# A change to a kernel

A Trainium2 kernel in raw Bass. Each change is traced through the code before it is run; then its result is given, and at the end why.

## The inputs

From the reference program:

~~~python
kernel_name = 'mk_flamingo_gated_d1_seqx_r8_6bb5d5'
~~~

The reference program's inputs, by name, type and shape:

~~~text
x: float32 [64, 128, 128]
ctx_1024: float32 [64, 77, 128]
mask_1x1xSxS2_ik0: int32 [1, 1, 128, 77]
g_xattn: float32 [1]
g_ffn: float32 [1]
L0_xattn_Wq: float32 [8, 8]
L0_xattn_Wk: float32 [8, 8]
L0_xattn_Wv: float32 [8, 8]
L0_xattn_Wo: float32 [128, 128]
L0_xattn_bo: float32 [128]
L0_ffn_shared_w1: float32 [256, 128]
L0_ffn_shared_w2: float32 [128, 256]
L0_ffn_expert_w1: float32 [8, 256, 128]
L0_ffn_expert_w2: float32 [8, 128, 256]
L0_ffn_router_w: float32 [8, 128]
L0_ffn_ln_gamma: float32 [128]
L0_ffn_ln_beta: float32 [128]
~~~

## The kernel

This version passes the check below. Parts that the changes do not touch are left out, as marked.

~~~python
import numpy as np
import concourse.bass as bass
from concourse import mybir
from contextlib import ExitStack
FP32 = mybir.dt.float32
BF16 = mybir.dt.bfloat16
I32 = mybir.dt.int32
FP32R = mybir.dt.float32r
ALU = mybir.AluOpType
ACT = mybir.ActivationFunctionType
AX = mybir.AxisListType
P = 128
B, SQ, D = 64, 128, 128
SK = 77
H = 16
HD = D // H
GH = 4
G = H // GH
GR = P // G
GK = GH * SK
SP = SK + 1
CH = 3
CR = GH * SP // CH
PIECES = 6
QB = 4
NQ = B // QB
XC = 8
E, F = 8, 256
FB = F // P
NE = E + 1
EPS = 1e-5
TOKENS = B * SQ
REGION = TOKENS + P
ROW = D + 4
NT = -(-(TOKENS // P + E - 1) // 12) * 12
LG = 384
PARTS = 3
MR = P - SK
PAYS = 4
SLOTS = 6
NG = NT // 2 // SLOTS
MASKED = -1e20
BANK = 512
def ge(eng, sem, value):
    if not isinstance(value, int) or value > 0:
        eng.wait_ge(sem, value)
def build(nc, A):
    ctx = ExitStack()
    with ctx:
        def sb(name, shape, dt=FP32):
            return ctx.enter_context(nc.sbuf_tensor(name, shape, dt))
        def sem(name):
            return ctx.enter_context(nc.semaphore(name))
        PS = ctx.enter_context(nc.psum_tensor("PS", [P, 8, BANK], FP32))
        X = sb("X", [P, B, D])
        ctxq = sb("ctxq", [CR, 2, QB, CH, D])
        own = sb("own", [CR, CH, GR])
        ident = sb("ident", [P, P])
        identb = sb("identb", [P, P], BF16)
        ones = sb("ones", [P, P])
        headsel = sb("headsel", [P, H, HD])
# ... lines 62 to 66 left out
        seen = sb("seen", [P, 1])
        moving = sb("moving", [P, P], BF16)
        wq8 = sb("wq8", [P, HD])
        wk8 = sb("wk8", [P, HD])
# ... lines 71 to 76 left out
        MT = sb("MT", [P, P])
        WVO = sb("WVO", [P, D])
# ... lines 79 to 81 left out
        tgf = sb("tgf", [P, 1])
        bo = sb("bo", [P, D])
        gamma = sb("gamma", [P, 1])
        beta = sb("beta", [P, 1])
# ... lines 86 to 93 left out
        rw = sb("rw", [E, D])
        carrier = sb("carrier", [P, 1])
        act_carrier = sb("act_carrier", [P, 1])
        RWT = sb("RWT", [P, E])
        st = sb("st", [P, B, 6])
        mv = sb("mv", [P, B, 2])
        ve = sb("ve", [P, B])
        sd = sb("sd", [P, B])
        rstd = sb("rstd", [P, B])
        nmr = sb("nmr", [P, B])
        xn = sb("xn", [P, QB, D])
        hx = sb("hx", [P, QB, D])
        bo_part = sb("bo_part", [P, 3, D], BF16)
        bo_rest = sb("bo_rest", [P, D])
        bo3 = sb("bo3", [P, D], BF16)
        xT = sb("xT", [P, 2, QB * P])
        ctxp = sb("ctxp", [SK, QB, D])
        ctxT = sb("ctxT", [P, QB * SK])
        kp = sb("kp", [P, QB, SK])
        kbd = sb("kbd", [P, 2, QB, GH, SP])
        vm = sb("vm", [CR, 2, CH, G, GR])
        nm = sb("nm", [P, 2, H])
        nm_rest = sb("nm_rest", [P, H])
        nm3 = sb("nm3", [P, PARTS * H], BF16)
        shared = sb("shared", [P, 2 * G * CH * P])
        PT = shared[0:CR, :].rearrange("p (s g c) -> p s g c", s=2, g=G)
        rinv = sb("rinv", [P, P])
        oT = sb("oT", [P, P])
        lg = sb("lg", [P, B, E])
        lmax = sb("lmax", [P, B])
# ... lines 124 to 137 left out
        trib = sb("trib", [P, P], BF16)
        onesb = sb("onesb", [P, P], BF16)
        eqb = sb("eqb", [P, B, E], BF16)
        region0 = sb("region0", [P, NE])
# ... lines 142 to 170 left out
        rest = sb("rest", [P, 2 * P])
        hpart = sb("hpart", [P, 2, 3, 2 * P], BF16)
        x_in = [sem(f"x_in{c}") for c in range(XC)]
        qk_in, w_in, ffw_in = sem("qk_in"), sem("w_in"), sem("ffw_in")
        masks_early, qk_ready, MT_psum, MT_copied = (sem(x) for x in ("masks_early", "qk_ready", "MT_psum", "MT_copied"))
        pairs_ready, lists_ready = sem("pairs_ready"), sem("lists_ready")
        ctx_in = [sem("ctx_in0"), sem("ctx_in1")]
        ctx_zeroed = sem("ctx_zeroed")
        pool_c, dve_c = sem("pool_step"), sem("dve_step")
        consts_ready, var_ready, sd_ready, stats_ready = (sem(x) for x in ("consts_ready", "var_ready", "sd_ready", "stats_ready"))
        tanh_ready, bd_ready, wo_psum, wo_copied = (sem(x) for x in ("tanh_ready", "bd_ready", "wo_psum", "wo_copied"))
        wvo_psum, quantised, wT_psum, wT_copied = (sem(x) for x in ("wvo_psum", "quantised", "wT_psum", "wT_copied"))
        bo_ready, top_ready, gexp_ready = (sem(x) for x in ("bo_ready", "top_ready", "gexp_ready"))
        xn_ready, vm_ready = sem("xn_ready"), sem("vm_ready")
        xT_psum, xT_copied = sem("xT_psum"), sem("xT_copied")
        ctxT_psum, ctxT_copied, ctxp_in = sem("ctxT_psum"), sem("ctxT_copied"), sem("ctxp_in")
        kp_psum, kp_copied, kbd_ready = sem("kp_psum"), sem("kp_copied"), sem("kbd_ready")
        maskpad_ready = sem("maskpad_ready")
        maskT_psum, maskT_copied = sem("maskT_psum"), sem("maskT_copied")
        scores_ready, max_ready = sem("scores_ready"), sem("max_ready")
        split_step, nm_split = sem("split_step"), sem("nm_split")
        nmT_psum, moving_ready = sem("nmT_psum"), sem("moving_ready")
        shifted, exp_done = sem("shifted"), sem("exp_done")
        pv_done, o_ready, proj_done, x1_done = sem("pv_done"), sem("o_ready"), sem("proj_done"), sem("x1_done")
        x1_stats, rinv_done = sem("x1_stats"), sem("rinv_done")
        h_ready, hT_psum, hT_copied, logits_done = sem("h_ready"), sem("hT_psum"), sem("hT_copied"), sem("logits_done")
        aggregated, logits_kept = sem("aggregated"), sem("logits_kept")
        root_step = sem("root_step")
        eq_ready, ranks_psum, pos_ready, tables_ready = (sem(x) for x in ("eq_ready", "ranks_psum", "pos_ready", "tables_ready"))
        pay_ready = sem("pay_ready")
        rw_psum, rw_copied = sem("rw_psum"), sem("rw_copied")
        sorted_out = [sem(f"sorted_out{k}") for k in range(PAYS)]
        pads_out, carried, act_carried = sem("pads_out"), sem("carried"), sem("act_carried")
        tile_in = [sem(f"tile_in{k}") for k in range(SLOTS)]
        xh_ready, tileT_psum, tileT_copied, h_part, split_done = (sem(x) for x in ("xh_ready", "tileT_psum", "tileT_copied", "h_part", "split_done"))
        zs_psum, zr_psum, silu_done, y_psum, y_sum, res_ready = (sem(x) for x in ("zs_psum", "zr_psum", "silu_done", "y_psum", "y_sum", "res_ready"))
        out_done = [sem(f"out_done{k}") for k in range(SLOTS)]
        block = ctx.enter_context(nc.Block())
        N_W = 8
        FIRST = B // XC
        @block.sync
        def _(sp):
            def load_x(c):
                n = B // XC
                sp.dma_start(X[:, c * n:(c + 1) * n, :],
                             A["x"][c * n:(c + 1) * n].rearrange("b q d -> q b d")).then_inc(x_in[c], 16)
            def load_ctx(q, s):
                ge(sp, vm_ready, QB * (q - 1))
                for i in range(GH):
                    row, end = i * SP, i * SP + SK
                    while row < end:
                        c = row // CR
                        stop = min(end, (c + 1) * CR)
                        k = row - i * SP
                        sp.dma_start(ctxq[row - c * CR:stop - c * CR, s, :, c, :],
                                     A["ctx"][bass.ds(q * QB, QB), k:k + stop - row].rearrange("b k d -> k b d")).then_inc(ctx_in[s], 16)
                        row = stop
            def load_ctxp(q):
                ge(sp, ctxT_psum, q)
                sp.dma_start(ctxp[:], A["ctx"][q * QB:(q + 1) * QB].rearrange("b k d -> k b d")).then_inc(ctxp_in, 16)
            load_x(0)
# ... lines 232 to 256 left out
            sp.wait_ge(pads_out, 16 * NE)
            def group(g, first=False):
                for k in range(SLOTS):
                    if not first:
                        sp.wait_ge(out_done[k], 32 * g)
                    for a in range(2):
                        row = sp.value_load(tile_row[0:1, bass.ds((g * SLOTS + k) * 2 + a, 1)], min_val=0, max_val=E * REGION)
                        sp.dma_start(tin[:, k, a, :], A["rows"][bass.ds(row, P), :]).then_inc(tile_in[k], 16)
# ... lines 265 to 270 left out
        def _(pool):
            n = [0]
            def step(ins):
                n[0] += 1
                ins.then_inc(pool_c, 1)
                pool.wait_ge(pool_c, n[0])
            def band(t, pattern, base_lo, base_hi, cm):
                step(nc.gpsimd.affine_select(out=t, in_=t, compare_op=ALU.is_ge, fill=0.0, base=base_lo,
                                             pattern=pattern, channel_multiplier=cm))
                step(nc.gpsimd.affine_select(out=t, in_=t, compare_op=ALU.is_ge, fill=0.0, base=base_hi,
                                             pattern=[[-s, c] for s, c in pattern], channel_multiplier=-cm))
# ... lines 282 to 302 left out
            def expand_keys(b):
                q, j = b // QB, b % QB
                pool.wait_ge(kp_copied, q + 1)
                ge(pool, shifted, 2 * (b - 2 * QB) + 2)
                nc.gpsimd.tensor_tensor(kbd[:, q % 2, j, :, 0:SK], kp[:, j].unsqueeze(1).broadcast_to([P, GH, SK]),
                                        rowsel[:].unsqueeze(2).broadcast_to([P, GH, SK]), ALU.mult).then_inc(kbd_ready, 1)
# ... lines 309 to 312 left out
            step(nc.gpsimd.affine_select(out=pairs, in_=pairs, compare_op=ALU.not_equal, fill=1.0,
                                         base=-MR, pattern=[[0, H], [-1, SK]], channel_multiplier=1))
            for part_ in range(PARTS):
                step(nc.gpsimd.affine_select(out=pairs, in_=pairs, compare_op=ALU.not_equal, fill=1.0,
                                             base=-part_ * H, pattern=[[-1, H], [0, SK]], channel_multiplier=1))
            pool.sem_inc(pairs_ready, 1)
            def build_lists():
                step(nc.gpsimd.affine_select(out=trib[:], in_=onesb[:], compare_op=ALU.is_ge, fill=0.0, base=-1,
                                             pattern=[[1, P]], channel_multiplier=-1))
                for i in range(E):
                    step(nc.gpsimd.memset(rank[:, i:i + 1], float(E - i)))
                for i in range(NE):
                    step(nc.gpsimd.memset(region0[:, i:i + 1], float(i * REGION)))
                step(nc.gpsimd.iota(num_i[:], pattern=[[1, NT]], base=0, channel_multiplier=0))
                step(nc.gpsimd.tensor_copy(num[:], num_i[:]))
                step(nc.gpsimd.iota(tok_i[:], pattern=[[SQ, B]], base=0, channel_multiplier=1))
                step(nc.gpsimd.memset(padding[:], 0.0))
                step(nc.gpsimd.memset(padding[:, ROW - 1:ROW].bitcast(I32), TOKENS))
                pool.sem_inc(lists_ready, 1)
            def two_heads(t, chunk, group_):
                return bass.AP(t.tensor, t.offset, [list(t.ap[0]), [chunk + HD, CH], [group_, G], [1, 2 * HD]])
            def make_vm(b):
                q, j = b // QB, b % QB
                if j == 0:
                    pool.wait_ge(ctx_in[q % 2], 16 * PIECES * (q // 2 + 1))
                ge(pool, pv_done, b - 1)
                nc.gpsimd.tensor_tensor(two_heads(vm[:, b % 2], P, GR), two_heads(ctxq[:, q % 2, j], D, GR),
                                        two_heads(own[:], GR, 0), ALU.mult).then_inc(vm_ready, 1)
            def split_max(b):
                pool.wait_ge(max_ready, 2 * b + 2)
                ge(pool, nmT_psum, b)
                nc.gpsimd.tensor_copy(nm3[:, 0:H], nm[:, b % 2]).then_inc(split_step, 1)
                pool.wait_ge(split_step, 3 * b + 1)
                nc.gpsimd.tensor_tensor(nm_rest[:], nm[:, b % 2], nm3[:, 0:H], ALU.subtract).then_inc(split_step, 1)
                pool.wait_ge(split_step, 3 * b + 2)
                nc.gpsimd.tensor_copy(nm3[:, H:2 * H], nm_rest[:]).then_inc(split_step, 1)
                pool.wait_ge(split_step, 3 * b + 3)
                nc.gpsimd.tensor_tensor(nm3[:, 2 * H:3 * H], nm_rest[:], nm3[:, H:2 * H], ALU.subtract).then_inc(nm_split, 1)
            def root(q, part_):
                of = slice(q * QB, (q + 1) * QB)
                if part_ == 0:
                    pool.wait_ge(aggregated, QB * (q + 1))
                for k, (to, in0, in1, op) in enumerate((
                        (veq[:], mv[:, of, 1], var_scale[:], ALU.mult), (veq[:], veq[:], var_add[:], ALU.add),
                        (invq[:], veq[:], mhalf[:], ALU.pow), (sdq[:], invq[:], invq[:], ALU.mult),
                        (sdq[:], sdq[:], veq[:], ALU.mult), (sdq[:], sdq[:], mhalf[:], ALU.mult),
                        (sdq[:], sdq[:], threehalf[:], ALU.add), (rstd[:, of], invq[:], sdq[:], ALU.mult),
                        (nmr[:, of], mv[:, of, 0], rstd[:, of], ALU.mult), (nmr[:, of], nmr[:, of], minus[:], ALU.mult))):
                    if (k >= 4) == part_:
                        nc.gpsimd.tensor_tensor(to, in0, in1, op).then_inc(root_step, 1)
                        pool.wait_ge(root_step, 10 * q + k + 1)
            for b in range(B):
                q, j = b // QB, b % QB
                if j == 1 and q >= 2:
                    root(q - 2, 1)
                if b >= 1:
                    make_vm(b - 1)
                if j >= 1 and q + 1 < NQ:
                    expand_keys(b + QB - 1)
                if j == 0 and q >= 1:
                    expand_keys(b + QB - 1)
                if j == 0 and q >= 2:
                    root(q - 2, 0)
                split_max(b)
                if b == 0:
                    build_lists()
            make_vm(B - 1)
            for q in (NQ - 2, NQ - 1):
                root(q, 0)
                root(q, 1)
            def carry(n):
                pool.wait_ge(carried, n + 1)
                nc.gpsimd.tensor_tensor(carrier[:], rank[:, 0:1], rank[:, 0:1], ALU.add).then_inc(carried, 1)
            nc.gpsimd.memset(carrier[:], 0.0).then_inc(carried, 1)
            def row_of(idx):
                return bass.IndirectOffsetOnAxis(ap=idx.bitcast(mybir.dt.uint32), axis=0)
            def sort_quad(q, s):
                pool.wait_ge(pay_ready, q + 1)
                carry(q)
                for j in range(QB):
                    nc.gpsimd.indirect_dma_start(out=A["rows"][:, :], out_offset=row_of(pay_i[:, s, j:j + 1]),
                                                 in_=pay[:, s, j, :], in_offset=None).then_inc(sorted_out[s], 16)
            with pool.Fori(0, NQ // PAYS) as i4:
                for s in range(PAYS):
                    sort_quad(PAYS * i4 + s, s)
            def group(g):
                for k in range(SLOTS):
                    pool.wait_ge(res_ready, g * SLOTS + k + 1)
                    carry(NQ + g * SLOTS + k)
                    for a in range(2):
                        nc.gpsimd.indirect_dma_start(out=A["out"].rearrange("b q d -> (b q) d"),
                                                     out_offset=row_of(tin[:, k, a, ROW - 1:ROW]),
                                                     in_=res[:, k, a, :], in_offset=None,
                                                     bounds_check=TOKENS - 1, oob_is_err=False).then_inc(out_done[k], 16)
            with pool.Fori(0, NG) as gi:
                group(gi)
        @block.vector
        def _(dve):
            n = [0]
            def step(ins, signal=None):
                if signal is not None:
                    ins.then_inc(signal, 1)
                    dve.wait_ge(signal, 1)
                    return
                n[0] += 1
                ins.then_inc(dve_c, 1)
                dve.wait_ge(dve_c, n[0])
            def gather_stats(lo, hi):
                for b in range(lo, hi):
                    if b % (B // XC) == 0:
                        dve.wait_ge(x_in[b // (B // XC)], 16)
                    ins = nc.vector.bn_stats(st[:, b, :], X[:, b, :])
                step(ins)
                for b in range(lo, hi):
                    ins = nc.vector.bn_aggr(mv[:, b, :], st[:, b, :])
                step(ins)
            def add_eps(of, nth):
                nc.vector.tensor_scalar(ve[:, of], mv[:, of, 1], EPS, None, ALU.add).then_inc(var_ready, 1)
                dve.wait_ge(var_ready, nth)
            def scales(of, nth):
                dve.wait_ge(sd_ready, nth)
                step(nc.vector.reciprocal(rstd[:, of], sd[:, of]))
                step(nc.vector.tensor_tensor(sd[:, of], rstd[:, of], rstd[:, of], ALU.mult))
                step(nc.vector.tensor_tensor(sd[:, of], sd[:, of], ve[:, of], ALU.mult))
                step(nc.vector.tensor_scalar(sd[:, of], sd[:, of], -0.5, 1.5, ALU.mult, ALU.add))
                step(nc.vector.tensor_tensor(rstd[:, of], rstd[:, of], sd[:, of], ALU.mult))
                step(nc.vector.tensor_scalar(rstd[:, of], rstd[:, of], seen[:], None, ALU.mult))
                nc.vector.scalar_tensor_tensor(nmr[:, of], mv[:, of, 0], -1.0, rstd[:, of], ALU.mult, ALU.mult).then_inc(stats_ready, 1)
                dve.wait_ge(stats_ready, nth)
# ... lines 442 to 449 left out
            step(nc.vector.tensor_reduce(seen[:], maskneg[:, 0], AX.X, ALU.max))
            step(nc.vector.tensor_scalar(seen[:], seen[:], 0.0, None, ALU.is_equal))
            gather_stats(0, FIRST)
            add_eps(slice(0, FIRST), 1)
            dve.wait_ge(MT_psum, 1)
            step(nc.vector.tensor_copy(MT[:], PS[:, 1, 0:P]), MT_copied)
            scales(slice(0, FIRST), 1)
            dve.wait_ge(w_in, 16 * N_W)
            step(nc.vector.tensor_tensor(wv_bd[:], wv8[:].unsqueeze(1).broadcast_to([P, H, HD]), headsel[:], ALU.mult))
            dve.wait_ge(tanh_ready, 1)
            step(nc.vector.tensor_scalar(bo[:], bo[:], tgx[:], None, ALU.mult), bd_ready)
            dve.wait_ge(wo_psum, 1)
            step(nc.vector.tensor_copy(woT[:], PS[:, 0, 0:P]), wo_copied)
            dve.wait_ge(wvo_psum, 1)
            step(nc.vector.tensor_scalar(WVO[:], PS[:, 0, 0:D], tgx[:], None, ALU.mult))
            dve.wait_ge(rw_psum, 1)
            step(nc.vector.tensor_copy(RWT[:], PS[:, 4, 0:E]), rw_copied)
            def split_bias():
                step(nc.vector.tensor_copy(bo_part[:, 0], bo[:]))
                step(nc.vector.tensor_tensor(bo_rest[:], bo[:], bo_part[:, 0], ALU.subtract))
                step(nc.vector.tensor_copy(bo_part[:, 1], bo_rest[:]))
                step(nc.vector.tensor_tensor(bo_rest[:], bo_rest[:], bo_part[:, 1], ALU.subtract))
                step(nc.vector.tensor_copy(bo_part[:, 2], bo_rest[:]))
                step(nc.vector.tensor_scalar(bo3[:], bo_part[:, 0], ident[:, 0:1], None, ALU.mult))
                step(nc.vector.scalar_tensor_tensor(bo3[:], bo_part[:, 1], ident[:, 1:2], bo3[:], ALU.mult, ALU.add))
                step(nc.vector.scalar_tensor_tensor(bo3[:], bo_part[:, 2], ident[:, 2:3], bo3[:], ALU.mult, ALU.add), bo_ready)
            split_bias()
            def take_max(b, u):
                dve.wait_ge(scores_ready, 2 * b + u + 1)
                ge(dve, nm_split, b - 1)
                nc.vector.tensor_reduce(nm[:, b % 2, 2 * u * GH:2 * (u + 1) * GH].rearrange("p (g i) -> p g i", g=2),
                                        PS[:, 0:2, 0:GK].rearrange("p g (i k) -> p g i k", k=SK),
                                        AX.X, ALU.max, negate=True).then_inc(max_ready, 1)
            def normalise(b):
                dve.wait_ge(pv_done, b + 1)
                nc.vector.reciprocal(rinv[:], PS[:, 7, P:2 * P]).then_inc(rinv_done, 1)
                dve.wait_ge(rinv_done, b + 1)
                ge(dve, proj_done, b)
                nc.vector.tensor_tensor(oT[:], PS[:, 7, 0:P], rinv[:], ALU.mult).then_inc(o_ready, 1)
            def residual(b):
                dve.wait_ge(proj_done, b + 1)
                xb = X[:, bass.ds(b, 1), :].squeeze(1)
                nc.vector.tensor_tensor(xb, xb, PS[:, 7, 2 * P:3 * P], ALU.add).then_inc(x1_done, 1)
                dve.wait_ge(x1_done, b + 1)
                nc.vector.bn_stats(st[:, bass.ds(b, 1), :].squeeze(1), xb).then_inc(x1_stats, 1)
            def aggregate(b):
                dve.wait_ge(x1_stats, b + 1)
                nc.vector.bn_aggr(mv[:, b, :], st[:, b, :]).then_inc(aggregated, 1)
            def keep_logits(q, quads=1):
                nc.vector.tensor_copy(lg[:, q * QB:(q + quads) * QB, :],
                                      PS[:, 7, LG:LG + quads * QB * E].rearrange("p (b e) -> p b e", e=E)).then_inc(logits_kept, 1)
            for t in range(B + 3):
                if t < B:
                    take_max(t, 0)
# ... lines 504 to 519 left out
            def route(part_):
# ... lines 521 to 524 left out
                step(nc.vector.tensor_reduce(lmax[:, half_], l, AX.X, ALU.max))
                step(nc.vector.tensor_tensor(l, l, lmax[:, half_].unsqueeze(2).broadcast_to(shape), ALU.subtract))
                step(nc.vector.tensor_scalar(q_, l, 0.0, None, ALU.is_equal))
                step(nc.vector.tensor_tensor(q_, q_, rank[:].unsqueeze(1).broadcast_to(shape), ALU.mult))
                step(nc.vector.tensor_reduce(best[:, half_], q_, AX.X, ALU.max))
                nc.vector.tensor_tensor(q_, q_, best[:, half_].unsqueeze(2).broadcast_to(shape), ALU.is_equal).then_inc(top_ready, 1)
                dve.wait_ge(top_ready, part_ + 1)
                nc.vector.tensor_copy(eqb[:, half_], q_).then_inc(eq_ready, 1)
                dve.wait_ge(ranks_psum, part_ + 1)
# ... lines 534 to 549 left out
                step(nc.vector.tensor_copy(pos_i[:, half_], pos[:, half_]))
                dve.wait_ge(gexp_ready, part_ + 1)
                step(nc.vector.tensor_reduce(topp[:, half_], gate[:, half_], AX.X, ALU.add))
                nc.vector.reciprocal(topp[:, half_], topp[:, half_]).then_inc(pos_ready, 1)
# ... lines 554 to 592 left out
            step(nc.vector.tensor_scalar(wabs2[:], wabs2[:], tgf[:], None, ALU.mult))
            def quantise(w, s, hh, nh, neg, signal=None):
                shape = list(w.shape)
                step(nc.vector.tensor_tensor(neg, w, nh.broadcast_to(shape), ALU.is_lt))
                step(nc.vector.tensor_tensor(w, w, hh.broadcast_to(shape), ALU.is_gt))
                step(nc.vector.tensor_tensor(w, w, neg, ALU.subtract))
                if s is not None:
                    step(nc.vector.tensor_tensor(w, w, s.broadcast_to(shape), ALU.mult), signal)
# ... lines 601 to 607 left out
            def normalise_tile(g, k):
                n = g * SLOTS + k
                dve.wait_ge(tile_in[k], 32 * (g + 1))
                ge(dve, tileT_psum, n - 1)
                for a in range(2):
                    ins = nc.vector.tensor_scalar(xh[:, k % 2, a], tin[:, k, a, 0:D], tin[:, k, a, D:D + 1],
                                                  tin[:, k, a, D + 1:D + 2], ALU.mult, ALU.add)
                ins.then_inc(xh_ready, 1)
# ... lines 616 to 628 left out
            def combine(g, k):
                n = g * SLOTS + k
                dve.wait_ge(y_psum, n + 1)
                y = PS[:, 4 + k % 2, :].rearrange("p (a w d) -> p a w d", a=2, w=2)
                nc.vector.tensor_tensor(res[:, k], tin[:, k, :, 0:D], y[:, :, 0], ALU.add).then_inc(y_sum, 1)
                dve.wait_ge(y_sum, n + 1)
                for a in range(2):
                    ins = nc.vector.scalar_tensor_tensor(res[:, k, a], y[:, a, 1], tin[:, k, a, D + 2:D + 3], res[:, k, a],
                                                         ALU.mult, ALU.add)
                ins.then_inc(res_ready, 1)
            normalise_tile(0, 0)
            normalise_tile(0, 1)
            split(0, 0)
            def group(g, first=False, last=False):
                for k in range(SLOTS):
                    if k < SLOTS - 2:
# ... lines 645 to 661 left out
        def _(act):
# ... lines 663 to 669 left out
            act.dma_start(gf[:], A["g_f"].unsqueeze(0).broadcast_to([P, 1])).then_inc(w_in, 16)
            act.dma_start(bo[:], A["bo"].unsqueeze(0).broadcast_to([P, D])).then_inc(w_in, 16)
            act.dma_start(gamma[:], A["gamma"].unsqueeze(1)).then_inc(w_in, 16)
            act.dma_start(beta[:], A["beta"].unsqueeze(1)).then_inc(w_in, 16)
            act.dma_start(rw[:], A["rw"][:, :]).then_inc(w_in, 16)
            def roots_of(of, nth):
                act.wait_ge(var_ready, nth)
                nc.scalar.activation(sd[:, of], ve[:, of], ACT.Sqrt).then_inc(sd_ready, 1)
            roots_of(slice(0, FIRST), 1)
            def normalised(to, b):
                return nc.scalar.activation(to[:, b % QB, :], X[:, b, :], ACT.Identity, bias=nmr[:, b:b + 1], scale=rstd[:, b:b + 1])
            def make_xn(q, pair):
                if q == 2:
                    act.wait_ge(stats_ready, 2)
                if pair == 0:
                    ge(act, xT_psum, q)
                normalised(xn, QB * q + 2 * pair)
                ins = normalised(xn, QB * q + 2 * pair + 1)
                if pair == 1:
                    ins.then_inc(xn_ready, 1)
            def make_h(q, pair):
                if pair == 0:
                    act.wait_ge(root_step, 10 * q + 10)
                    ge(act, hT_psum, q)
                normalised(hx, QB * q + 2 * pair)
                ins = normalised(hx, QB * q + 2 * pair + 1)
                if pair == 1:
                    ins.then_inc(h_ready, 1)
            def copy_h(q):
                act.wait_ge(hT_psum, q + 1)
                nc.scalar.activation(hq[:], PS[:, 6, :], ACT.Identity,
                                     bias=beta[:], scale=gamma[:]).then_inc(hT_copied, 1)
            def copy_xT(q):
                act.wait_ge(xT_psum, q + 1)
                ge(act, shifted, 2 * QB * (q - 1))
                nc.scalar.copy(xT[:, q % 2], PS[:, 6, :]).then_inc(xT_copied, 1)
            def copy_ctxT(q):
                act.wait_ge(ctxT_psum, q + 1)
                nc.scalar.copy(ctxT[:], PS[:, 6, 0:QB * SK]).then_inc(ctxT_copied, 1)
            def copy_kp(q):
                act.wait_ge(kp_psum, q + 1)
                ge(act, kbd_ready, QB * q)
                nc.scalar.copy(kp[:].rearrange("p j k -> p (j k)"), PS[:, 6, 0:QB * SK]).then_inc(kp_copied, 1)
            def copy_max(b):
                act.wait_ge(nmT_psum, b + 1)
                ge(act, shifted, 2 * b)
                nc.scalar.copy(moving[0:PARTS * H, :], PS[0:PARTS * H, 6, 0:P]).then_inc(moving_ready, 1)
            def exps(b, u):
                act.wait_ge(shifted, 2 * b + 2 - u)
                ge(act, pv_done, b - 1)
                nc.scalar.activation(PT[:, b % 2, 2 * u:2 * u + 2, :], PS[0:CR, 2 + 2 * u:4 + 2 * u, 0:CH * P], ACT.Exp,
                                     scale=float(1.0 / np.sqrt(HD))).then_inc(exp_done, 1)
            copy_ctxT(0)
            copy_kp(0)
            act.wait_ge(stats_ready, 1)
            make_xn(0, 0)
            make_xn(0, 1)
            act.wait_ge(maskT_psum, 1)
            nc.scalar.copy(moving[:], PS[:, 5, 0:P]).then_inc(maskT_copied, 1)
            act.wait_ge(maskT_copied, 1)
            copy_xT(0)
            act.wait_ge(w_in, 16 * N_W)
            nc.scalar.activation(tgx[:], gx[:], ACT.Tanh)
            nc.scalar.activation(tgf[:], gf[:], ACT.Tanh).then_inc(tanh_ready, 1)
            nc.scalar.copy(act_carrier[:], gx[:]).then_inc(act_carried, 1)
            copy_ctxT(1)
            make_xn(1, 0)
# ... lines 737 to 766 left out
            def fill_pay(q, s):
                quad_ = slice(q * QB, (q + 1) * QB) if isinstance(q, int) else bass.ds(q * QB, QB)
                nc.scalar.copy(pay[:, s, :, 0:D], X[:, quad_, :])
                for col, t in ((0, rstd), (1, nmr), (2, topp)):
                    nc.scalar.copy(pay[:, s, :, D + col:D + col + 1], t[:, quad_].unsqueeze(2))
                nc.scalar.copy(pay[:, s, :, D + 3:ROW].bitcast(I32), tok_i[:, quad_].unsqueeze(2))
                nc.scalar.copy(pay_i[:, s], pos_i[:, quad_]).then_inc(pay_ready, 1)
            def exp_logits(part_):
                half_ = slice(part_ * B // 2, (part_ + 1) * B // 2)
                act.wait_ge(top_ready, part_ + 1)
                nc.scalar.activation(gate[:, half_], lg[:, half_], ACT.Exp).then_inc(gexp_ready, 1)
            exp_logits(0)
            act.wait_ge(pos_ready, 1)
# ... lines 780 to 787 left out
            with act.Fori(0, NQ // PAYS - 2) as i4:
                for s in range(PAYS):
                    act.wait_ge(sorted_out[s], 16 * QB * (i4 + 2))
                    act.wait_ge(act_carried, PAYS * i4 + s + 1)
                    nc.scalar.copy(act_carrier[:], gx[:]).then_inc(act_carried, 1)
                    fill_pay(PAYS * (i4 + 2) + s, s)
            def copy_tileT(g, k):
                n = g * SLOTS + k
                act.wait_ge(tileT_psum, n + 1)
                ge(act, split_done, n - 1)
                nc.scalar.activation(hT[:, k % 2], PS[:, 6, 0:2 * P], ACT.Identity,
                                     bias=beta[:], scale=gamma[:]).then_inc(tileT_copied, 1)
# ... lines 800 to 815 left out
            copy_tileT(0, 0)
            def group(g, last=False):
                experts = nc.values_load_multi_w_load_instructions(
                    tile_e[0:1, bass.ds(2 * SLOTS * g, 2 * SLOTS)], engines=[mybir.EngineType.Activation], min_val=0, max_val=E - 1,
                    skip_runtime_bounds_check_because="tile_e is a count of 0 or more, kept to E - 1 by a minimum")[1]
                for k in range(SLOTS):
                    if k < SLOTS - 1:
                        copy_tileT(g, k + 1)
                    elif not last:
                        copy_tileT(g + 1, 0)
                    silus(g, k, experts[2 * k:2 * k + 2])
# ... lines 827 to 831 left out
        def _(pe):
            def keep_busy(n):
                for _ in range(n):
                    nc.tensor.matmul(PS[:, 3, :], onesb[:], onesb[:].unsqueeze(1).broadcast_to([P, BANK // P, P]),
                                     start=True, stop=True)
# ... lines 837 to 839 left out
            nc.tensor.matmul(PS[:, 1, 0:P], wk_bd[:].rearrange("p h d -> p (h d)"),
                             wq_bd[:].rearrange("p h d -> p (h d)"), start=True, stop=True).then_inc(MT_psum, 1)
            def transpose_x(q):
                pe.wait_ge(xn_ready, q + 1)
                for j in range(QB):
                    ins = nc.tensor.transpose(PS[:, 6, j * P:(j + 1) * P], xn[:, j, :], ident[:])
                ins.then_inc(xT_psum, 1)
            def transpose_ctx(q):
                pe.wait_ge(ctxp_in, 16 * (q + 1))
                for j in range(QB):
                    ins = nc.tensor.transpose(PS[:, 6, j * SK:(j + 1) * SK], ctxp[:, j, :], ident[0:SK, 0:SK])
                ins.then_inc(ctxT_psum, 1)
            def project_keys(q):
                pe.wait_ge(ctxT_copied, q + 1)
                nc.tensor.matmul(PS[:, 6, 0:QB * SK], MT[:], ctxT[:], start=True, stop=True).then_inc(kp_psum, 1)
            def put_mask(b, u):
                ge(pe, max_ready, 2 * b + u)
                for v in range(2):
                    nc.tensor.matmul(PS[:, v, 0:GK], identb[:], maskneg[:].rearrange("p i k -> p (i k)"),
                                     start=True, stop=False)
            def scores(b, u):
                q, j = b // QB, b % QB
                if u == 0:
                    if j == 0:
                        pe.wait_ge(xT_copied, q + 1)
                    pe.wait_ge(kbd_ready, b + 1)
                for v in range(2):
                    g = 2 * u + v
                    r = slice(g * GR, (g + 1) * GR)
                    ins = nc.tensor.matmul(PS[:, v, 0:GK].rearrange("p (i k) -> p i k", k=SK), xT[r, q % 2, j * P:(j + 1) * P],
                                           kbd[r, q % 2, j, :, 0:SK], start=False, stop=True, tile_position=(g * GR, 0))
                ins.then_inc(scores_ready, 1)
            def transpose_max(b):
                pe.wait_ge(nm_split, b + 1)
                misc_free(b)
                nc.tensor.matmul(PS[0:PARTS * H, 6, 0:P], nm3[:], identb[:], start=True, stop=True).then_inc(nmT_psum, 1)
            def scores_of_pairs(b, u):
                q, j = b // QB, b % QB
                ge(pe, exp_done, 2 * b - u)
                for c in range(CH):
                    for g in (2 * u, 2 * u + 1):
                        r = slice(g * GR, (g + 1) * GR)
                        nc.tensor.matmul(PS[0:CR, 2 + g, c * P:(c + 1) * P],
                                         kbd[r, q % 2, j].rearrange("p i k -> p (i k)")[:, c * CR:(c + 1) * CR],
                                         xT[r, q % 2, j * P:(j + 1) * P], start=c == 0, stop=False,
                                         tile_position=(g * GR, 0), skip_group_check=True)
            def shift(b, u):
                pe.wait_ge(moving_ready, b + 1)
                if b == 0:
                    pe.wait_ge(pairs_ready, 1)
                    pe.wait_ge(maskT_copied, 1)
                for g in (2 * u, 2 * u + 1):
                    for c in range(CH):
                        ins = nc.tensor.matmul(PS[0:CR, 2 + g, c * P:(c + 1) * P],
                                               pairsel[:, g].rearrange("p i k -> p (i k)")[:, c * CR:(c + 1) * CR],
                                               moving[:], start=False, stop=c == CH - 1, skip_group_check=True)
                ins.then_inc(shifted, 1)
            def weigh(b):
                pe.wait_ge(exp_done, 2 * b + 2)
                ge(pe, o_ready, b)
                ge(pe, x1_done, b)
                for w, col in ((own[:], P), (vm[:, b % 2], 0)):
                    if col == 0:
                        pe.wait_ge(vm_ready, b + 1)
                    for c in range(CH):
                        for g in range(G):
                            ins = nc.tensor.matmul(PS[g * GR:(g + 1) * GR, 7, col:col + P], w[:, c, :] if col else w[:, c, g, :],
                                                   PT[:, b % 2, g, c * P:(c + 1) * P], start=c == 0, stop=c == CH - 1,
                                                   tile_position=(0, g * GR))
                ins.then_inc(pv_done, 1)
            def project(b, logits_of=None):
                pe.wait_ge(o_ready, b + 1)
                ge(pe, x1_done, b)
                if b == 0:
                    pe.wait_ge(bo_ready, 1)
                nc.tensor.matmul(PS[:, 7, 2 * P:2 * P + D], oT[:], WVO[:], start=True, stop=False)
                ins = nc.tensor.matmul(PS[:, 7, 2 * P:2 * P + D], onesb[:], bo3[:], start=False, stop=True)
                if logits_of is not None:
                    ins = logits()
                ins.then_inc(proj_done, 1)
            def transpose_h(q):
                pe.wait_ge(h_ready, q + 1)
                for j in range(QB):
                    ins = nc.tensor.transpose(PS[:, 6, j * P:(j + 1) * P], hx[:, j, :], ident[:])
                ins.then_inc(hT_psum, 1)
            def logits(slot=0):
                for j in range(QB):
                    ins = nc.tensor.matmul(PS[:, 7, LG + (slot * QB + j) * E:LG + (slot * QB + j + 1) * E],
                                           hq[:, j * P:(j + 1) * P], RWT[:], start=True, stop=True)
                return ins
            def misc_free(b):
                q, j = b // QB, b % QB
                if j == 0 and q + 1 < NQ:
                    pe.wait_ge(kp_copied, q + 2)
                if j == 1 and q + 1 < NQ:
                    pe.wait_ge(xT_copied, q + 2)
                if j == 2 and q + 2 < NQ:
                    pe.wait_ge(ctxT_copied, q + 3)
                if j == 3 and q >= 2:
                    pe.wait_ge(hT_copied, q - 1)
            def misc(b):
                q, j = b // QB, b % QB
                ge(pe, moving_ready, b)
                if j == 0 and q + 1 < NQ:
                    project_keys(q + 1)
                if j == 1 and q + 1 < NQ:
                    transpose_x(q + 1)
                if j == 2 and q + 2 < NQ:
                    transpose_ctx(q + 2)
                if j == 3 and q >= 2:
                    transpose_h(q - 2)
            pe.wait_ge(maskpad_ready, 1)
            nc.tensor.matmul(PS[:, 5, 0:P], maskpad[:], identb[:], start=True, stop=True).then_inc(maskT_psum, 1)
            transpose_ctx(0)
            pe.wait_ge(MT_copied, 1)
# ... lines 955 to 958 left out
            keep_busy(4)
            pe.wait_ge(bd_ready, 1)
            nc.tensor.transpose(PS[:, 0, 0:P], wo_sb[:], ident[:]).then_inc(wo_psum, 1)
            pe.wait_ge(wo_copied, 1)
            nc.tensor.matmul(PS[:, 0, 0:P], wv_bd[:].rearrange("p h d -> p (h d)"), woT[:],
                             start=True, stop=True).then_inc(wvo_psum, 1)
            nc.tensor.transpose(PS[:, 4, 0:E], rw[:], ident[0:E, 0:E]).then_inc(rw_psum, 1)
            pe.wait_ge(rw_copied, 1)
            pe.wait_ge(xT_copied, 1)
# ... lines 968 to 970 left out
            for t in range(B + 3):
# ... lines 972 to 977 left out
                if t >= 3:
                    project(t - 3, t // QB - 3 if t % QB == 2 and 3 <= t // QB < NQ else None)
                if t < B:
                    misc(t)
                    put_mask(t, 1)
                if 1 <= t < B + 1:
                    shift(t - 1, 1)
                if t < B:
                    scores(t, 1)
                if 1 <= t < B + 1:
                    scores_of_pairs(t - 1, 0)
                if 2 <= t < B + 2:
                    weigh(t - 2)
                if 1 <= t < B + 1:
                    shift(t - 1, 0)
            pe.wait_ge(x1_done, B)
            logits(0)
            for q, slot in ((NQ - 2, 1), (NQ - 1, 2)):
                transpose_h(q)
                pe.wait_ge(hT_copied, q + 1)
                ins = logits(slot)
            ins.then_inc(logits_done, 1)
            for part_ in range(2):
                half_ = eqb[:, part_ * B // 2:(part_ + 1) * B // 2].rearrange("p b e -> p (b e)")
                pe.wait_ge(eq_ready, part_ + 1)
                nc.tensor.matmul(PS[:, 2 * part_, 0:B // 2 * E], trib[:], half_, start=True, stop=True)
                nc.tensor.matmul(PS[:, 2 * part_ + 1, 0:B // 2 * E], onesb[:], half_, start=True, stop=True).then_inc(ranks_psum, 1)
            pe.wait_ge(quantised, 1)
            for e in range(NE):
                if e >= 2:
                    pe.wait_ge(wT_copied, e - 1)
                for f in range(FB):
                    nc.tensor.transpose(PS[:, 2 * (e % 2), f * P:(f + 1) * P], w1n[:, e, f, :], ident[:])
                for f in range(FB):
                    ins = nc.tensor.transpose(PS[:, 2 * (e % 2) + 1, f * P:(f + 1) * P],
                                              w2n[:, e, f * P:(f + 1) * P], ident[:])
                ins.then_inc(wT_psum, 1)
            def load_experts(first_tile, n):
                return nc.values_load_multi_w_load_instructions(
                    tile_e[0:1, bass.ds(first_tile, n)], engines=[mybir.EngineType.PE], min_val=0, max_val=E - 1,
                    skip_runtime_bounds_check_because="tile_e is a count of 0 or more, kept to E - 1 by a minimum")[1]
            def transpose_tile(g, k):
                n = g * SLOTS + k
                pe.wait_ge(xh_ready, n + 1)
                ge(pe, tileT_copied, n)
                for a in range(2):
                    ins = nc.tensor.transpose(PS[:, 6, a * P:(a + 1) * P], xh[:, k % 2, a], ident[:])
                ins.then_inc(tileT_psum, 1)
            def first_layer(g, k, experts):
                n = g * SLOTS + k
                s = k % 2
                pe.wait_ge(split_done, n + 1)
                ge(pe, silu_done, n - 1)
                for f in range(FB):
                    for h in range(3):
# ... lines 1033 to 1059 left out
            transpose_tile(0, 0)
            def group(g, first=False, last=False):
                experts = load_experts(0, 2 * SLOTS) if first else load_experts(2 * SLOTS * g - 4, 2 * SLOTS + 4)
                if not first:
# ... lines 1064 to 1079 left out
NAMES = {"x": "x", "ctx": "ctx_1024", "mask": "mask_1x1xSxS2_ik0", "g_x": "g_xattn", "g_f": "g_ffn",
# ... lines 1081 to 1083 left out
def kernel(**inputs):
# ... lines 1085 to 1088 left out
    for short, name in NAMES.items():
        a = np.ascontiguousarray(inputs[name])
        arrays[f"in_{short}"] = a
        args[short] = nc.dram_tensor(f"in_{short}", a.shape, mybir.dt.from_np(a.dtype), kind="ExternalInput").ap()
    args["out"] = nc.dram_tensor("out", (B, SQ, D), FP32, kind="ExternalOutput").ap()
    args["rows"] = nc.dram_tensor("rows", (E * REGION + P, ROW), FP32, kind="Internal").ap()
# ... lines 1095 to 1098 left out
~~~

## The check

Each version is built for the chip and then run in the instruction-level simulator with its race detector on. The run must end, and the outputs must be finite and agree with the reference within bounds. A version can fail by a data race, a semaphore race, a deadlock, NaN or inf, wrong values, a read of memory that it has not written, or a refusal by the build. The simulator fills memory that was never written with NaN and refuses most reads of bytes that still belong to an earlier tile.

## Change 1, to the kernel above

~~~diff
--- before.py
+++ after.py
@@ -103,9 +103,6 @@
         nmr = sb("nmr", [P, B])
         xn = sb("xn", [P, QB, D])
         hx = sb("hx", [P, QB, D])
-        bo_part = sb("bo_part", [P, 3, D], BF16)
-        bo_rest = sb("bo_rest", [P, D])
-        bo3 = sb("bo3", [P, D], BF16)
         xT = sb("xT", [P, 2, QB * P])
         ctxp = sb("ctxp", [SK, QB, D])
         ctxT = sb("ctxT", [P, QB * SK])
@@ -180,7 +177,7 @@
         consts_ready, var_ready, sd_ready, stats_ready = (sem(x) for x in ("consts_ready", "var_ready", "sd_ready", "stats_ready"))
         tanh_ready, bd_ready, wo_psum, wo_copied = (sem(x) for x in ("tanh_ready", "bd_ready", "wo_psum", "wo_copied"))
         wvo_psum, quantised, wT_psum, wT_copied = (sem(x) for x in ("wvo_psum", "quantised", "wT_psum", "wT_copied"))
-        bo_ready, top_ready, gexp_ready = (sem(x) for x in ("bo_ready", "top_ready", "gexp_ready"))
+        top_ready, gexp_ready = sem("top_ready"), sem("gexp_ready")
         xn_ready, vm_ready = sem("xn_ready"), sem("vm_ready")
         xT_psum, xT_copied = sem("xT_psum"), sem("xT_copied")
         ctxT_psum, ctxT_copied, ctxp_in = sem("ctxT_psum"), sem("ctxT_copied"), sem("ctxp_in")
@@ -192,6 +189,7 @@
         nmT_psum, moving_ready = sem("nmT_psum"), sem("moving_ready")
         shifted, exp_done = sem("shifted"), sem("exp_done")
         pv_done, o_ready, proj_done, x1_done = sem("pv_done"), sem("o_ready"), sem("proj_done"), sem("x1_done")
+        bias_added = sem("bias_added")
         x1_stats, rinv_done = sem("x1_stats"), sem("rinv_done")
         h_ready, hT_psum, hT_copied, logits_done = sem("h_ready"), sem("hT_psum"), sem("hT_copied"), sem("logits_done")
         aggregated, logits_kept = sem("aggregated"), sem("logits_kept")
@@ -338,6 +336,11 @@
                 ge(pool, pv_done, b - 1)
                 nc.gpsimd.tensor_tensor(two_heads(vm[:, b % 2], P, GR), two_heads(ctxq[:, q % 2, j], D, GR),
                                         two_heads(own[:], GR, 0), ALU.mult).then_inc(vm_ready, 1)
+            def add_bias(b):
+                if b == 0:
+                    pool.wait_ge(bd_ready, 1)
+                pool.wait_ge(xn_ready, b // QB + 1)
+                nc.gpsimd.tensor_tensor(X[:, b, :], X[:, b, :], bo[:], ALU.add).then_inc(bias_added, 1)
             def split_max(b):
                 pool.wait_ge(max_ready, 2 * b + 2)
                 ge(pool, nmT_psum, b)
@@ -373,6 +376,7 @@
                     expand_keys(b + QB - 1)
                 if j == 0 and q >= 2:
                     root(q - 2, 0)
+                add_bias(b)
                 split_max(b)
                 if b == 0:
                     build_lists()
@@ -464,16 +468,6 @@
             step(nc.vector.tensor_scalar(WVO[:], PS[:, 0, 0:D], tgx[:], None, ALU.mult))
             dve.wait_ge(rw_psum, 1)
             step(nc.vector.tensor_copy(RWT[:], PS[:, 4, 0:E]), rw_copied)
-            def split_bias():
-                step(nc.vector.tensor_copy(bo_part[:, 0], bo[:]))
-                step(nc.vector.tensor_tensor(bo_rest[:], bo[:], bo_part[:, 0], ALU.subtract))
-                step(nc.vector.tensor_copy(bo_part[:, 1], bo_rest[:]))
-                step(nc.vector.tensor_tensor(bo_rest[:], bo_rest[:], bo_part[:, 1], ALU.subtract))
-                step(nc.vector.tensor_copy(bo_part[:, 2], bo_rest[:]))
-                step(nc.vector.tensor_scalar(bo3[:], bo_part[:, 0], ident[:, 0:1], None, ALU.mult))
-                step(nc.vector.scalar_tensor_tensor(bo3[:], bo_part[:, 1], ident[:, 1:2], bo3[:], ALU.mult, ALU.add))
-                step(nc.vector.scalar_tensor_tensor(bo3[:], bo_part[:, 2], ident[:, 2:3], bo3[:], ALU.mult, ALU.add), bo_ready)
-            split_bias()
             def take_max(b, u):
                 dve.wait_ge(scores_ready, 2 * b + u + 1)
                 ge(dve, nm_split, b - 1)
@@ -488,6 +482,7 @@
                 nc.vector.tensor_tensor(oT[:], PS[:, 7, 0:P], rinv[:], ALU.mult).then_inc(o_ready, 1)
             def residual(b):
                 dve.wait_ge(proj_done, b + 1)
+                dve.wait_ge(bias_added, b + 1)
                 xb = X[:, bass.ds(b, 1), :].squeeze(1)
                 nc.vector.tensor_tensor(xb, xb, PS[:, 7, 2 * P:3 * P], ALU.add).then_inc(x1_done, 1)
                 dve.wait_ge(x1_done, b + 1)
@@ -713,7 +708,7 @@
             def copy_max(b):
                 act.wait_ge(nmT_psum, b + 1)
                 ge(act, shifted, 2 * b)
-                nc.scalar.copy(moving[0:PARTS * H, :], PS[0:PARTS * H, 6, 0:P]).then_inc(moving_ready, 1)
+                nc.scalar.copy(moving[0:PARTS * H, :], PS[0:PARTS * H, 2, 0:P]).then_inc(moving_ready, 1)
             def exps(b, u):
                 act.wait_ge(shifted, 2 * b + 2 - u)
                 ge(act, pv_done, b - 1)
@@ -871,8 +866,8 @@
                 ins.then_inc(scores_ready, 1)
             def transpose_max(b):
                 pe.wait_ge(nm_split, b + 1)
-                misc_free(b)
-                nc.tensor.matmul(PS[0:PARTS * H, 6, 0:P], nm3[:], identb[:], start=True, stop=True).then_inc(nmT_psum, 1)
+                ge(pe, exp_done, 2 * b)
+                nc.tensor.matmul(PS[0:PARTS * H, 2, 0:P], nm3[:], identb[:], start=True, stop=True).then_inc(nmT_psum, 1)
             def scores_of_pairs(b, u):
                 q, j = b // QB, b % QB
                 ge(pe, exp_done, 2 * b - u)
@@ -910,10 +905,7 @@
             def project(b, logits_of=None):
                 pe.wait_ge(o_ready, b + 1)
                 ge(pe, x1_done, b)
-                if b == 0:
-                    pe.wait_ge(bo_ready, 1)
-                nc.tensor.matmul(PS[:, 7, 2 * P:2 * P + D], oT[:], WVO[:], start=True, stop=False)
-                ins = nc.tensor.matmul(PS[:, 7, 2 * P:2 * P + D], onesb[:], bo3[:], start=False, stop=True)
+                ins = nc.tensor.matmul(PS[:, 7, 2 * P:2 * P + D], oT[:], WVO[:], start=True, stop=True)
                 if logits_of is not None:
                     ins = logits()
                 ins.then_inc(proj_done, 1)
@@ -939,7 +931,8 @@
                     pe.wait_ge(hT_copied, q - 1)
             def misc(b):
                 q, j = b // QB, b % QB
-                ge(pe, moving_ready, b)
+                if b > 0:
+                    misc_free(b - 1)
                 if j == 0 and q + 1 < NQ:
                     project_keys(q + 1)
                 if j == 1 and q + 1 < NQ:
@@ -991,6 +984,7 @@
                 if 1 <= t < B + 1:
                     shift(t - 1, 0)
             pe.wait_ge(x1_done, B)
+            misc_free(B - 1)
             logits(0)
             for q, slot in ((NQ - 2, 1), (NQ - 1, 2)):
                 transpose_h(q)
~~~

### Trace

1. The diff in order.
   - Drops SBUF `bo_part`, `bo_rest`, `bo3`.
   - Drops semaphore `bo_ready`, adds `bias_added`.
   - Adds Pool `add_bias(b)`, which updates `X[:, b, :]` from `bo`, and calls it before `split_max(b)`.
   - Removes `split_bias` on Vector.
   - `residual` gains a wait on `bias_added`.
   - `copy_max` reads bank 2 instead of bank 6.
   - `transpose_max` writes bank 2, waits `exp_done` 2b, and loses `misc_free(b)`.
   - `project` loses the bias matmul and the `bo_ready` wait.
   - `misc(b)` trades the `moving_ready` wait for `misc_free(b - 1)`.
   - `misc_free(B - 1)` is added before the final `logits(0)`.

2. Bias value. Formerly `bo3` held the three bf16 parts of `bo`, one per partition 0, 1, 2 (through `ident` columns), and `onesb` summed them into every row. `bo` is loaded with `broadcast_to([P, D])`, so each partition holds the whole vector, scaled by `tgx` under `bd_ready`. `X[p, b, d] + bo[d]` is the same sum in fp32. `add_bias(0)` waits `bd_ready` 1, and later calls follow on the same queue. All operands are SBUF, legal for Pool. The value holds.

3. Does the bias reach X before a reader that needs the plain x? Plain readers are `bn_stats` and `normalised(xn, ...)`. `xn_ready` q+1 is incremented by the last activation of the quad; the Trainium skill gives ScalarE a strict FIFO, so all four reads are past. For b=0, 4, 63 the wait is 1, 2, 16. Quads 0 and 1 follow `stats_ready` 1, after `gather_stats(0, FIRST)`; `make_xn(2)` waits `stats_ready` 2, the second scaling, whose call is left out. Only `X[:, b]` is written, so another batch's reads do not overlap.

4. Later users of X: `residual(b)` waits `bias_added` b+1 before its read and write; `bn_stats` follows `x1_done`; `make_h` follows `root_step`, which follows `aggregated`. `fill_pay` comes after routing. `bias_added` has a single in-order producer, so no other increment can meet the wait.

5. Can the new Pool waits form a cycle? `split_max(b)` right after needs `max_ready` 2b+2, from scores that already need `xT_copied` q+1 and so `xn_ready` q+1. At b=4 the wait is `xn_ready` 2, and `transpose_x(1)` in `misc(1)` needed the same. `bd_ready` is raised by Vector before its loop, after `tanh_ready`; ScalarE reaches tanh with no dependence on the Pool batch loop. `residual(b)` needs `proj_done` b+1, which stands behind `nm_split` b+1, which Pool issues after `add_bias(b)`. No cycle comes from these waits.

6. What went with `bo_ready`? It also ordered `WVO` before `project(0)`. Now `o_ready` 1 is raised by `normalise(0)` on Vector, after the `WVO` step and its `dve_c` wait. `onesb` is still used elsewhere and still built. The single matmul has `start=True, stop=True`, a complete group in bank 7. Covered.

7. Bank 6 order. `misc(b)` writes bank 6 and now waits for the copy of what `misc(b-1)` wrote. At b=1: `misc_free(0)` waits `kp_copied` 2, the copy of `project_keys(1)`. At b=2: `xT_copied` 2. At b=3: `ctxT_copied` 3. At b=4: nothing at j=3, q=0, as `misc(3)` wrote nothing. At b=12: `misc_free(11)` waits `hT_copied` 1 for `transpose_h(0)`. `misc(0)` had no wait before either (value 0). The maximum has left bank 6, so `moving_ready` is not needed there.

8. Does `logits` still find `hq` filled? `transpose_h(q-3)` is in `misc(4q-1)`; `misc(4q)` waits `hT_copied` q-2; `project` with logits runs at t=4q+2. For q=3: written at t=11, waited at t=12, used at t=14. The last, `misc(63)`, is `transpose_h(13)`; `misc_free(63)` waits `hT_copied` 14 before `logits(0)` and before `transpose_h(14)` reuses bank 6. The added tail line suffices.

9. Bank 2 before the maximum. `scores_of_pairs(b,0)` and `shift(b,0)` fill banks 2 and 3; `exps(b,0)` reads them. `exps(b,1)` waits `shifted` 2b+1 and `exps(b,0)` waits 2b+2, so counts 2b+1 and 2b+2 likely fall in that order. `transpose_max(b)` waits `exp_done` 2b, so `exps(b-1,0)` has finished reading. For b=0 no exps precede it; for b=1 the value is 2, for b=63 it is 126.

10. Bank 2 after the maximum. Can `scores_of_pairs(b,0)` overwrite it before `copy_max(b)` reads? In iteration t=b+1, `shift(t-1,1)` waits `moving_ready` t first, then `scores_of_pairs(t-1,0)` follows on TensorE. `moving_ready` b+1 is the completion of `copy_max(b)`. Between, the printed TensorE writes go to banks 0, 1, 4, 5, 6, 7. `start=c == 0` then clears and overwrites bank 2, so the stale 48 rows cannot leak into the sum.

11. Does waiting for `exp_done` 2b block? `exps(b-1,0)` needs `shifted` 2b, given by `shift(b-1,0)` at the end of the preceding TensorE iteration, and `pv_done` b-2, also earlier. TensorE owes it nothing later. On ScalarE a cycle would need `copy_max(b)`, or another instruction that waits for TensorE work issued after `transpose_max(b)`, queued ahead of `exps(b-1,0)`; the main ScalarE loop is in left-out lines. `copy_max(b)` already waits `shifted` 2b, exactly the count `exps(b-1,0)` needs; the printed lines leave the order open and show no cycle.

12. Space shrinks, and one semaphore replaces another. The riskiest new access is `PS[0:PARTS * H, 2, 0:P]` between two uses of bank 2; `ge(pe, exp_done, 2 * b)` closes the front and `pe.wait_ge(moving_ready, b + 1)` in `shift` closes the back. The remaining doubt is the unprinted ScalarE order, which could only give a deadlock. The forecast is a pass.

Verdict before the run: it passes the check (chance of passing: 75 in 100).

### Result

The version passed the check. It also gave the right result on a Trainium2 chip.

## Why change 1 passed

A near version failed with a data race:

~~~text
PsumBankConflict: PSUM bank conflict (core 0): DVE READ(PS) and the earlier PE WRITE(PS) both use PSUM bank 0, partitions 0-31, and nothing orders them: the earlier instruction is PE instruction #56 and engine DVE is only synchronized with PE instructions through #49.
Prior Instruction I-6405 :  PE Matmult wait:S[nm_split]>=1 out=[dt.float32@PS_set+384:[[4096, 48], [1, 128]]] in=[dt.bfloat16@identb_set:[[128, 128], [1, 128]], dt.bfloat16@nm3_set:[[48, 128], [1, 48]]] start_tensor_calc=True stop_tensor_calc=True tile_size=(128, 64) tile_position=(0, 0)  update:S[nmT_psum]++1
[cut]
~~~

From that version to this one:

~~~diff
--- before.py
+++ after.py
@@ -35,5 +35,4 @@
 NT = -(-(TOKENS // P + E - 1) // 12) * 12
 LG = 384
-NM = 384
 PARTS = 3
 MR = P - SK
@@ -710,5 +709,5 @@
                 act.wait_ge(nmT_psum, b + 1)
                 ge(act, shifted, 2 * b)
-                nc.scalar.copy(moving[0:PARTS * H, :], PS[0:PARTS * H, 0, NM:NM + P]).then_inc(moving_ready, 1)
+                nc.scalar.copy(moving[0:PARTS * H, :], PS[0:PARTS * H, 2, 0:P]).then_inc(moving_ready, 1)
             def exps(b, u):
                 act.wait_ge(shifted, 2 * b + 2 - u)
@@ -868,5 +867,6 @@
             def transpose_max(b):
                 pe.wait_ge(nm_split, b + 1)
-                nc.tensor.matmul(PS[0:PARTS * H, 0, NM:NM + P], nm3[:], identb[:], start=True, stop=True).then_inc(nmT_psum, 1)
+                ge(pe, exp_done, 2 * b)
+                nc.tensor.matmul(PS[0:PARTS * H, 2, 0:P], nm3[:], identb[:], start=True, stop=True).then_inc(nmT_psum, 1)
             def scores_of_pairs(b, u):
                 q, j = b // QB, b % QB
~~~

The most fragile place is the new home of the transposed maximum, `PS[0:PARTS * H, 2, 0:P]`.

The near version put it in bank 0, columns 384 to 511. The message gives PE #56 writing `PS_set+384` over 48 partitions after `nm_split>=1`, and a DVE read of bank 0 ordered with PE only through #49. The reader is likely `take_max(1, 0)`, whose `PS[:, 0:2, 0:GK]` covers columns 0 to 307. Its `scores_ready` wait covers only the scores. The columns are disjoint, but the PSUM page of the Trainium skill makes the bank and quadrant the unit of collision.

The printed batch-loop code uses bank 2 only from TensorE and ScalarE, so the Vector maxima no longer share the maximum's bank. In front, `ge(pe, exp_done, 2 * b)` holds the write until `exps(b-1, 0)` has read the bank. Behind, `pe.wait_ge(moving_ready, b + 1)` in `shift(b, 1)` precedes `scores_of_pairs(b, 0)` on the TensorE queue, so `copy_max(b)` has read the maximum before it is overwritten with `start=c == 0`.

Bank 6 keeps its order through `misc_free(b - 1)` and the tail `misc_free(B - 1)`. The bias add is held after the plain reads by `xn_ready` and before the residual by `bias_added`.

The trace in hindsight. Steps 9 and 10 decided it: `exp_done` 2b in front of the bank 2 write and `moving_ready` b+1 behind it, 126 and 64 for the last batch. Steps 7 and 8 also recount correctly for bank 6 and `hq`.

Step 11 left the ScalarE order open, because the main loop is left out; the pass shows that no deadlock arose in this run. Step 3 leaned on the unprinted call behind `stats_ready` 2, and step 10 on the unprinted place of `transpose_max`; the clean race check settles both for this build. The trace did not consider bank 0, which this version does not use for the maximum.

To carry over. When a small matmul result moves into another PSUM bank, list every engine that touches that bank in the same quadrants, whatever the columns, and find a wait before the write and one after the read.
